# Self-attention start-up: split input and weight loads, a separate staging buffer for the output projection weight, and layer-norm statistics spread over the set-up work

A Trainium2 kernel in raw Bass, reviewed for correctness before it was run.

## The reference

~~~python
import numpy as np
import jax
import jax.numpy as jnp
def _softmax(x, axis=-1):
    return jax.nn.softmax(x, axis=axis)
def _gelu(x):
    return jax.nn.gelu(x, approximate=True)
def _silu(x):
    return jax.nn.silu(x)
def _sigmoid(x):
    return jax.nn.sigmoid(x)
def _layernorm(x, axis=-1, eps=1e-05):
    m = jnp.mean(x, axis=axis, keepdims=True)
    v = jnp.var(x, axis=axis, keepdims=True)
    return (x - m) / jnp.sqrt(v + eps)
def _scatter_add(tgt, idx, src, axis=0):
    return tgt.at[idx].add(src)
def _segment_sum(src, seg, n):
    return jax.ops.segment_sum(src, seg, n)
kernel_name = 'mk_decoder_preln_d1_seqx_r8_92bb44'
def setup_inputs(seed: int=0):
    np.random.seed(seed)
    _w = jnp.asarray
    def _rec_inputs():
        import jax
        import jax.numpy as jnp
        _rk = jax.random.key(seed)
        x = -0.0003929 + 0.9999 * jax.random.normal(jax.random.fold_in(_rk, 1), (8, 256, 256), jnp.float32)
        _lenS = 256 - jax.random.randint(jax.random.fold_in(_rk, 7), (8,), 0, max(1, 256 // 4) + 1, jnp.int32)
        _lenS2 = 64 - jax.random.randint(jax.random.fold_in(_rk, 8), (8,), 0, max(1, 64 // 4) + 1, jnp.int32)
        _ctx_1024P = jax.random.normal(jax.random.fold_in(_rk, 11), (8, 16, 128), jnp.float32)
        _ctx_1024c = jax.random.dirichlet(jax.random.fold_in(_rk, 511), 0.3 * jnp.ones((16,), jnp.float32), (8, 64))
        _ctx_1024t = jnp.einsum('bsk,bkd->bsd', _ctx_1024c, _ctx_1024P)
        _ctx_1024t = _ctx_1024t * jax.lax.rsqrt(jnp.mean(jnp.square(_ctx_1024t)) + 1e-12) * 0.953939
        ctx_1024 = -0.000494167 + 1.00018 * (_ctx_1024t + 0.3 * jax.random.normal(jax.random.fold_in(_rk, 611), (8, 64, 128), jnp.float32))
        _validS = jnp.arange(256)[None, :] < _lenS[:, None]
        _validS2 = jnp.arange(64)[None, :] < _lenS2[:, None]
        _causal = jnp.tril(jnp.ones((256, 256), dtype=bool))
        mask_BxS2_bf1 = jnp.ones((8, 64), dtype=bool)
        return (x, ctx_1024, mask_BxS2_bf1)
    x, ctx_1024, mask_BxS2_bf1 = _rec_inputs()
    def _L0_attn_setup():
        import jax, jax.numpy as jnp
        import numpy as np
        B, S, HID = (1, 512, 256)
        NH, NKV, D = (16, 4, 128)
        QPG = NH // NKV
        GROUP = (QPG + 2) * D
        TOTAL = NKV * GROUP
        key = jax.random.key(seed)
        k0, k1, k2 = jax.random.split(key, 3)
        x = jax.random.normal(k0, (B, S, HID), dtype=jnp.float32)
        weight_qkv = jax.random.normal(k1, (TOTAL, HID), dtype=jnp.float32) * 0.02
        weight_proj = jax.random.normal(k2, (HID, NH * D), dtype=jnp.float32) * 0.02
        return {'x': x, 'weight_qkv': weight_qkv, 'weight_proj': weight_proj}
    _L0_attn_all = _L0_attn_setup()
    _L0_attn_in = {k: v for k, v in _L0_attn_all.items() if k in ('weight_qkv', 'weight_proj')}
    del _L0_attn_all
    def _L0_xattn_setup():
        import jax, jax.numpy as jnp
        import numpy as np
        N_HEADS = 16
        N_KV_HEADS = 8
        HEAD_DIM = 128
        D_TEXT = 256
        D_VISION = 128
        GROUPS = N_HEADS // N_KV_HEADS
        key = jax.random.key(seed)
        ks = jax.random.split(key, 6)
        B, T_text, T_vis = (4, 256, 72)
        text_hidden = jax.random.normal(ks[0], (B, T_text, D_TEXT), dtype=jnp.float32)
        vision_tokens = jax.random.normal(ks[1], (B, T_vis, D_VISION), dtype=jnp.float32)
        vision_mask = jnp.ones((B, T_vis), dtype=bool)
        s = 0.02
        Wq = jax.random.normal(ks[2], (D_TEXT, N_HEADS * HEAD_DIM), dtype=jnp.float32) * s
        Wk = jax.random.normal(ks[3], (D_VISION, N_KV_HEADS * HEAD_DIM), dtype=jnp.float32) * s
        Wv = jax.random.normal(ks[4], (D_VISION, N_KV_HEADS * HEAD_DIM), dtype=jnp.float32) * s
        Wo = jax.random.normal(ks[5], (N_HEADS * HEAD_DIM, D_TEXT), dtype=jnp.float32) * s
        return {'text_hidden': text_hidden, 'vision_tokens': vision_tokens, 'vision_mask': vision_mask, 'Wq': Wq, 'Wk': Wk, 'Wv': Wv, 'Wo': Wo}
    _L0_xattn_all = _L0_xattn_setup()
    _L0_xattn_in = {k: v for k, v in _L0_xattn_all.items() if k in ('Wq', 'Wk', 'Wv', 'Wo')}
    del _L0_xattn_all
    def _L0_ffn_setup():
        import jax, jax.numpy as jnp
        import numpy as np
        NUM_EXPERTS = 8
        TOP_K = 2
        EMB = 256
        MLP = 512
        B, S = (4, 128)
        key = jax.random.key(seed)
        ks = jax.random.split(key, 5)
        scale_x = 1.0
        return {'x': jax.random.normal(ks[0], (B, S, EMB), dtype=jnp.float32), 'gate_kernel': jax.random.normal(ks[1], (EMB, NUM_EXPERTS), dtype=jnp.float32) / np.sqrt(EMB), 'w0_kernel': jax.random.normal(ks[2], (NUM_EXPERTS, EMB, MLP), dtype=jnp.float32) / np.sqrt(EMB), 'w1_kernel': jax.random.normal(ks[3], (NUM_EXPERTS, EMB, MLP), dtype=jnp.float32) / np.sqrt(EMB), 'wo_kernel': jax.random.normal(ks[4], (NUM_EXPERTS, MLP, EMB), dtype=jnp.float32) / np.sqrt(MLP)}
    _L0_ffn_all = _L0_ffn_setup()
    _L0_ffn_in = {k: v for k, v in _L0_ffn_all.items() if k in ('gate_kernel', 'w0_kernel', 'w1_kernel', 'wo_kernel')}
    del _L0_ffn_all
    return {'x': x, 'ctx_1024': ctx_1024, 'mask_BxS2_bf1': mask_BxS2_bf1, 'L0_attn_weight_qkv': _L0_attn_in['weight_qkv'], 'L0_attn_weight_proj': _L0_attn_in['weight_proj'], 'L0_xattn_Wq': _L0_xattn_in['Wq'], 'L0_xattn_Wk': _L0_xattn_in['Wk'], 'L0_xattn_Wv': _L0_xattn_in['Wv'], 'L0_xattn_Wo': _L0_xattn_in['Wo'], 'L0_ffn_gate_kernel': _L0_ffn_in['gate_kernel'], 'L0_ffn_w0_kernel': _L0_ffn_in['w0_kernel'], 'L0_ffn_w1_kernel': _L0_ffn_in['w1_kernel'], 'L0_ffn_wo_kernel': _L0_ffn_in['wo_kernel']}
def reference(x, ctx_1024, mask_BxS2_bf1, L0_attn_weight_qkv, L0_attn_weight_proj, L0_xattn_Wq, L0_xattn_Wk, L0_xattn_Wv, L0_xattn_Wo, L0_ffn_gate_kernel, L0_ffn_w0_kernel, L0_ffn_w1_kernel, L0_ffn_wo_kernel):
    import jax
    import jax.numpy as jnp
    def _L0_attn_ref(x, weight_qkv, weight_proj):
        import jax, jax.numpy as jnp
        import numpy as np
        B, S, HID = (1, 512, 256)
        NH, NKV, D = (16, 4, 128)
        QPG = NH // NKV
        GROUP = (QPG + 2) * D
        TOTAL = NKV * GROUP
        b, s, _ = x.shape
        qkv = jnp.einsum('bsh,ph->bsp', x, weight_qkv).reshape(b, s, NKV, GROUP)
        q = qkv[..., :QPG * D].reshape(b, s, NKV, QPG, D)
        k = qkv[..., QPG * D:(QPG + 1) * D]
        v = qkv[..., (QPG + 1) * D:]
        scale = 1.0 / jnp.sqrt(jnp.float32(D))
        scores = jnp.einsum('bsgqd,btgd->bgqst', q, k) * scale
        causal = jnp.tril(jnp.ones((s, s), dtype=bool))
        scores = jnp.where(causal, scores, jnp.finfo(scores.dtype).min)
        attn = jax.nn.softmax(scores, axis=-1)
        out = jnp.einsum('bgqst,btgd->bsgqd', attn, v)
        out = out.reshape(b, s, NH * D)
        return jnp.einsum('bse,he->bsh', out, weight_proj)
    def _L0_xattn_ref(text_hidden, vision_tokens, vision_mask, Wq, Wk, Wv, Wo):
        import jax, jax.numpy as jnp
        import numpy as np
        N_HEADS = 16
        N_KV_HEADS = 8
        HEAD_DIM = 128
        D_TEXT = 256
        D_VISION = 128
        GROUPS = N_HEADS // N_KV_HEADS
        B, T_text, _ = text_hidden.shape
        T_vis = vision_tokens.shape[1]
        scale = jnp.float32(np.sqrt(HEAD_DIM))
        q = (text_hidden @ Wq).reshape(B, T_text, N_HEADS, HEAD_DIM).transpose(0, 2, 1, 3)
        k = (vision_tokens @ Wk).reshape(B, T_vis, N_KV_HEADS, HEAD_DIM).transpose(0, 2, 1, 3)
        v = (vision_tokens @ Wv).reshape(B, T_vis, N_KV_HEADS, HEAD_DIM).transpose(0, 2, 1, 3)
        k = jnp.repeat(k, GROUPS, axis=1)
        v = jnp.repeat(v, GROUPS, axis=1)
        scores = jnp.einsum('bhtd,bhsd->bhts', q, k) / scale
        mask = vision_mask[:, None, None, :]
        scores = jnp.where(mask, scores, -jnp.inf)
        attn = jax.nn.softmax(scores, axis=-1)
        attn = jnp.nan_to_num(attn, nan=0.0)
        out = jnp.einsum('bhts,bhsd->bhtd', attn, v)
        out = out.transpose(0, 2, 1, 3).reshape(B, T_text, N_HEADS * HEAD_DIM)
        return out @ Wo
    def _L0_ffn_ref(x, gate_kernel, w0_kernel, w1_kernel, wo_kernel):
        import jax, jax.numpy as jnp
        import numpy as np
        NUM_EXPERTS = 8
        TOP_K = 2
        EMB = 256
        MLP = 512
        B, S = (4, 128)
        gate_logits = jnp.einsum('bsd,de->bse', x, gate_kernel)
        top_k_weights, top_k_indices = jax.lax.top_k(gate_logits, TOP_K)
        top_k_weights = jax.nn.softmax(top_k_weights.astype(jnp.float32), axis=-1).astype(x.dtype)
        one_hot = jax.nn.one_hot(top_k_indices, NUM_EXPERTS, dtype=x.dtype)
        combine = jnp.einsum('bsk,bske->bse', top_k_weights, one_hot)
        h0 = jnp.einsum('bsd,edm->bsem', x, w0_kernel)
        h1 = jnp.einsum('bsd,edm->bsem', x, w1_kernel)
        inter = jax.nn.silu(h0) * h1
        out = jnp.einsum('bse,bsem,emd->bsd', combine, inter, wo_kernel)
        return out
    x = x + _L0_attn_ref(_layernorm(x, axis=-1), L0_attn_weight_qkv, L0_attn_weight_proj)
    x = x + _L0_xattn_ref(_layernorm(x, axis=-1), ctx_1024, mask_BxS2_bf1, L0_xattn_Wq, L0_xattn_Wk, L0_xattn_Wv, L0_xattn_Wo)
    x = x + _L0_ffn_ref(_layernorm(x, axis=-1), L0_ffn_gate_kernel, L0_ffn_w0_kernel, L0_ffn_w1_kernel, L0_ffn_wo_kernel)
    return x
_drawn_inputs = setup_inputs
def setup_inputs(seed=0):
    import zlib
    import numpy as np
    out = dict(_drawn_inputs(seed))
    spreads = {}
    factors = {'L0_xattn_Wq': 4.371, 'L0_xattn_Wk': 3.76}
    for name, (base, spread) in spreads.items():
        noise = np.random.default_rng([zlib.crc32(name.encode()), seed]).standard_normal(out[name].shape)
        drawn = base * np.exp(spread * noise) if base else spread * noise
        out[name] = jnp.asarray(drawn.astype(out[name].dtype))
    for name, factor in factors.items():
        out[name] = (out[name] * factor).astype(out[name].dtype)
    return out
~~~

## The kernel before

This version passed the check below.

Parts that the change does not touch are left out, as marked.

~~~python
from contextlib import ExitStack
import concourse.bass as bass
from concourse import mybir
F32 = mybir.dt.float32
F32R = mybir.dt.float32r
BF16 = mybir.dt.bfloat16
I32 = mybir.dt.int32
U8 = mybir.dt.uint8
ALU = mybir.AluOpType
ACT = mybir.ActivationFunctionType
AX_X = mybir.AxisListType.X
P = 128
EPS = 1e-5
NEG = -1e30
BIG = 3e38
class Split:
    def __init__(self, hi, lo):
        self.hi, self.lo = hi, lo
    def __getitem__(self, at):
        return Split(self.hi[at], self.lo[at])
    def view(self, pattern, **sizes):
        return Split(self.hi.rearrange(pattern, **sizes), self.lo.rearrange(pattern, **sizes))
# ... lines 23 to 26 left out
class Uses:
    def __init__(self, first, body, quiet=()):
# ... lines 29 to 43 left out
        self.bank = {(part, name): bank for part, steps in enumerate((first, body)) for name, bank in steps}
    def count_full(self, p, name):
        if p is None:
            return self.full[0, name]
        return p * self.per_full[self.bank[1, name]] + self.full[1, name]
    def count_freed(self, p, name):
        if p is None:
            return self.freed[0, name]
        return p * self.per_freed[self.bank[1, name]] + self.freed[1, name]
    def bank_of(self, p, name):
        return self.bank[0 if p is None else 1, name]
class Common:
    pass
def self_attention(nc, cm, w_qkv, w_proj):
    B, S, HID, NT, D, HC = cm.B, cm.S, cm.HID, cm.NT, P, cm.HC
    NH = w_proj.shape[1] // D
    NKV = (w_qkv.shape[0] // D - NH) // 2
    QPG = NH // NKV
    NR = NH + 2 * NKV
    PAIRS, TP, TT = cm.PAIRS, cm.TP, cm.TT
    SCALE = float(D) ** -0.5
    UNITS = 2 * NH
    CW = P + 2 * P
    x_all, ident, bank = cm.x_all, cm.ident, cm.bank
    with ExitStack() as ctx:
        def sb(name, shape, dt=F32):
            return ctx.enter_context(nc.sbuf_tensor(name, shape, dt))
        def split(name, shape):
            return Split(sb(name + "_hi", shape, F32R), sb(name + "_lo", shape, F32R))
        def sem(name):
            return cm.sems.enter_context(nc.semaphore("a_" + name))
        causal = sb("causal", [P, CW])
        WqkvT = split("WqkvT", [P, HC, NR * D])
        WprojT = split("WprojT", [P, NH, HID])
        xn = sb("xn", [P, TT, HID])
        xnT = split("xnT", [P, HC, TP])
        kT = split("kT", [P, NKV, TP])
        v = split("v", [P, TT, NKV * D])
        qT = split("qT", [P, 2, TP])
        oT = split("oT", [P, 2, TP])
        pT = split("pT", [P, 2, CW])
        masked = sb("masked", [P, 2, CW])
        prob = sb("prob", [P, 3, CW])
        negmax = sb("negmax", [P, 4, 2])
        rowsum = sb("rowsum", [P, 4, 2])
        rinv = sb("rinv", [P, 4, 2])
        stage = sb("stage", [P, NR * HID])
        ln_stats = sb("ln_stats", [P, NT, 6])
        ln_mv = sb("ln_mv", [P, NT, 2])
        ln_var = sb("ln_var", [P, NT])
        ln_rstd = sb("ln_rstd", [P, NT])
        minus_half = sb("minus_half", [P, NT])
        full = {n: sem("full_" + n) for n in bank}
        half = {n: sem("half_" + n) for n in bank}
        free = {n: sem("free_" + n) for n in bank}
        x_loaded = sem("x_loaded")
        w_loaded = [sem(f"w_loaded{i}") for i in range(2)]
        ident_made = sem("ident_made")
        mask_made = sem("mask_made")
        stats_done = sem("stats_done")
        half_made = sem("half_made")
        var_ready = sem("var_ready")
        rstd_ready = sem("rstd_ready")
        xn_ready = sem("xn_ready")
        masked_ready = sem("masked_ready")
        exp_done = sem("exp_done")
        rinv_ready = sem("rinv_ready")
        prob_ready = sem("prob_ready")
        x_updated = sem("x_updated")
        setup_banks = ("q", "t", "s0", "s1", "o0")
        stage_qkv = stage[:].rearrange("p (r k) -> p r k", k=HID)
        stage_proj = stage[:, 0:2 * NH * D].rearrange("p (j e) -> p j e", j=2)
        fills = []
        for c in range(HC):
            for r in range(0, NR, 4):
                fills.append((WqkvT[:, c, r * P:(r + 4) * P],
                              [stage_qkv[:, r + i, c * P:(c + 1) * P] for i in range(4)]))
        QKV_FILLS = len(fills)
        for h in range(0, NH, 2):
            fills.append((WprojT[:, h:h + 2, :],
                          [stage_proj[:, i % 2, (h + i // 2) * P:(h + i // 2 + 1) * P] for i in range(4)]))
        setup = [(("w", i), setup_banks[i % len(setup_banks)]) for i in range(len(fills))]
        front = ([(("xt", c), "q") for c in range(HC)] + [(("k", g), ("q", "o0")[g % 2]) for g in range(NKV)]
                 + [(("v", t), ("s0", "s1")[t % 2]) for t in range(TT)] + [(("q", 0), "q")])
        body = []
        LAST = UNITS + 6
        for s in range(LAST):
            if s < UNITS:
                body.append((("scores", s), ("s0", "s1")[s % 2]))
                if s % 2 == 0 and s // 2 + 1 < NH:
                    body.append((("q", s // 2 + 1), "q"))
                if s >= 5 and s % 2 == 1 and (s - 5) // 2 < NH - 2:
                    body.append((("o", (s - 5) // 2), ("o0", "o1")[(s - 5) // 2 % 2]))
            if s >= 7 and s % 2 == 1 and (s - 7) // 2 < NH:
                body.append((("proj", (s - 7) // 2), None))
            if 0 <= s - 2 < UNITS:
# ... lines 140 to 150 left out
        body.append((("residual",), None))
        real = [(n, b) for n, b in body if b]
        uses = Uses(setup + front, [((n[1:] if n[0] == "next" else n), b) for n, b in real], quiet=("scores",))
        w_qkv_v = w_qkv.rearrange("(r p) k -> p r k", p=P)
        w_proj_v = w_proj.rearrange("(j p) e -> p j e", p=P)
        x_v = cm.x.rearrange("b (t p) k -> p (b t) k", p=P)
        def dst_of(name):
            what, i = name
            return {"w": lambda: (fills[i][0], 512), "xt": lambda: (xnT[:, i, :], TP), "k": lambda: (kT[:, i, :], TP),
                    "v": lambda: (v[:, i, :], NKV * D), "q": lambda: (qT[:, i % 2, :], TP),
                    "t": lambda: (pT[:, i % 2, :], CW), "o": lambda: (oT[:, i % 2, :], TP)}[what]()
        def passes(eng, run):
            with eng.Fori(0, PAIRS - 1) as p:
                for name, _ in body:
                    run(p, name)
            for name, _ in body:
                if not name[0].startswith("next"):
                    run(PAIRS - 1, name)
        with nc.Block() as block:
            @block.sync
            def _(sp):
                sp.dma_start(stage_qkv, w_qkv_v).then_inc(w_loaded[0], 16)
                sp.dma_start(x_all[:], x_v).then_inc(x_loaded, 16)
                at = ("w", QKV_FILLS - 1)
                sp.wait_ge(full[uses.bank_of(None, at)], uses.count_full(None, at))
                sp.dma_start(stage_proj, w_proj_v).then_inc(w_loaded[1], 16)
            @block.gpsimd
            def _(pool):
                pool.memset(ident[:], 0.0).then_inc(ident_made, 1)
                pool.memset(causal[:], 0.0).then_inc(mask_made, 1)
                pool.wait_ge(ident_made, 1)
                pool.affine_select(out=ident[:], in_=ident[:], compare_op=ALU.not_equal, fill=1.0, base=0,
                                   pattern=[[-1, P]], channel_multiplier=1).then_inc(ident_made, 1)
                pool.wait_ge(mask_made, 1)
                for at in (0, 2 * P):
                    pool.affine_select(out=causal[:, at:at + P], in_=causal[:, at:at + P], compare_op=ALU.is_ge,
                                       fill=NEG, base=0, pattern=[[-1, P]], channel_multiplier=1)\
                        .then_inc(mask_made, 1)
                pool.memset(minus_half[:], -0.5).then_inc(half_made, 1)
                pool.wait_ge(half_made, 1)
                pool.wait_ge(var_ready, 1)
                pool.tensor_tensor(ln_rstd[:], ln_var[:], minus_half[:], ALU.pow).then_inc(rstd_ready, 1)
                def run(p, name):
                    if name[0] != "scores":
                        return
                    u = name[1]
                    pool.wait_ge(rinv_ready, p * UNITS + (u + 1))
                    for i, (a, b) in enumerate(((0, P), (P, CW))):
                        pool.tensor_tensor(prob[:, u % 3, a:b], prob[:, u % 3, a:b],
                                           rinv[:, u % 4, i:i + 1].to_broadcast([P, b - a]), ALU.mult)\
                            .then_inc(prob_ready, 1)
                passes(pool, run)
            @block.scalar
            def _(act):
                def high(p, name):
                    n = uses.bank_of(p, name)
                    dst, width = dst_of(name)
                    act.wait_ge(full[n], uses.count_full(p, name))
                    act.activation(dst.hi, bank[n][:, 0:width], ACT.Copy).then_inc(half[n], 1)
                for name, _ in setup + front:
                    high(None, name)
                def run(p, name):
                    if name[0] == "next":
# ... lines 214 to 223 left out
                                           bias=negmax[:, s % 4, i:i + 1],
                                           accum_out=rowsum[:, s % 4, i:i + 1]).then_inc(exp_done, 1)
                passes(act, run)
            @block.vector
            def _(dve):
                def low(p, name):
                    n = uses.bank_of(p, name)
                    dst, width = dst_of(name)
                    src = bank[n][:, 0:width]
                    if len(dst.lo.shape) == 3:
                        src = src.rearrange("p (a b) -> p a b", a=dst.lo.shape[1])
                    dve.wait_ge(half[n], uses.count_freed(p, name))
                    dve.tensor_tensor(dst.lo, src, dst.hi.bitcast(F32), ALU.subtract).then_inc(free[n], 1)
                def normalize(p, t):
                    xt = x_all[:, bass.ds(p * TT + t, 1), :].rearrange("p a k -> p (a k)")
                    mu = ln_mv[:, bass.ds(p * TT + t, 1), 0]
                    rs = ln_rstd[:, bass.ds(p * TT + t, 1)]
                    dve.tensor_scalar(xn[:, t, :], xt, mu, rs, ALU.subtract, ALU.mult).then_inc(xn_ready, 1)
                def invert(p, s):
                    dve.wait_ge(exp_done, p * 2 * UNITS + 2 * (s + 1))
                    dve.reciprocal(rinv[:, s % 4, :], rowsum[:, s % 4, :]).then_inc(rinv_ready, 1)
                dve.wait_ge(x_loaded, 16)
                for t in range(NT):
                    dve.bn_stats(ln_stats[:, t, :], x_all[:, t, :]).then_inc(stats_done, 1)
                for t in range(NT):
                    dve.wait_ge(stats_done, t + 1)
                    dve.bn_aggr(ln_mv[:, t, :], ln_stats[:, t, :]).then_inc(stats_done, 1)
                dve.wait_ge(stats_done, 2 * NT)
                dve.tensor_scalar(ln_var[:], ln_mv[:, :, 1], EPS, None, ALU.add).then_inc(var_ready, 1)
                for name, _ in setup:
                    low(None, name)
                dve.wait_ge(rstd_ready, 1)
                for t in range(TT):
                    normalize(0, t)
                for name, _ in front:
                    low(None, name)
                dve.wait_ge(mask_made, 3)
                def run(p, name):
                    if name[0] == "next":
                        low(p, name[1:])
                    elif name[0] == "next_xn":
                        normalize(p + 1, name[1])
                    elif name[0] in ("q", "o"):
                        low(p, name)
                    elif name[0] == "scores":
                        s = name[1]
                        n = uses.bank_of(p, name)
                        dve.wait_ge(full[n], uses.count_full(p, name))
                        if s == 0:
                            dve.tensor_copy(rinv[:, 3, :], ident[:, 0:2])
                        else:
                            invert(p, s - 1)
                        for i, (a, b) in enumerate(((0, P), (P, CW))):
                            dve.tensor_tensor_reduce(masked[:, s % 2, a:b], bank[n][:, a:b], causal[:, a:b],
                                                     -SCALE, BIG, ALU.add, ALU.min, negmax[:, s % 4, i:i + 1])\
                                .then_inc(masked_ready, 1)
                    elif name[0] == "t":
                        low(p, name)
                    elif name[0] == "residual":
                        for j, n in enumerate(("y0", "y1")):
                            dve.wait_ge(full[n], p + 1)
                            xt = x_all[:, bass.ds(p * TT + 2 * j, 2), :]
                            dve.tensor_tensor(xt, bank[n][:].rearrange("p (t k) -> p t k", t=2), xt, ALU.add)\
# ... lines 287 to 291 left out
            def _(pe):
                def wait_free(p, name):
# ... lines 294 to 299 left out
                    else:
                        pe.wait_ge(free[n], uses.count_freed(p, name) - (name[0] != "scores"))
                def fill(p, name):
                    what, i = name
                    n = uses.bank_of(p, name)
                    wait_free(p, name)
                    if what == "w":
                        for j, src in enumerate(fills[i][1]):
                            ins = pe.transpose(bank[n][:, j * P:(j + 1) * P], src, ident[:])
                    elif what == "xt":
                        for t in range(TT):
                            ins = pe.transpose(bank[n][:, t * P:(t + 1) * P], xn[:, t, i * P:(i + 1) * P], ident[:])
                    elif what == "v":
                        for c in range(HC):
                            wv = WqkvT.view("p c (g i d) -> p c g i d", g=NKV, d=D)[:, c, :, QPG + 1, :]
                            ins = mm3(pe, bank[n][:].rearrange("p (g d) -> p g d", g=NKV),
                                      xnT[:, c, i * P:(i + 1) * P], wv, c == 0, c == HC - 1)
                    else:
                        col = {"k": (i * (QPG + 2) + QPG) * D, "q": ((i // QPG) * (QPG + 2) + i % QPG) * D}[what]
                        for c in range(HC):
                            ins = mm3(pe, bank[n][:], WqkvT[:, c, col:col + D], xnT[:, c, :], c == 0, c == HC - 1)
                    ins.then_inc(full[n], 1)
                def wait_copied(p, name):
                    pe.wait_ge(free[uses.bank_of(p, name)], uses.count_freed(p, name))
                pe.wait_ge(ident_made, 2)
                for name, _ in setup:
                    if name == ("w", 0):
                        pe.wait_ge(w_loaded[0], 16)
                    if name == ("w", QKV_FILLS):
                        pe.wait_ge(w_loaded[1], 16)
                    fill(None, name)
                for name, _ in setup[-len(setup_banks):]:
                    wait_copied(None, name)
                pe.wait_ge(xn_ready, TT)
                for name, _ in front:
                    if name == ("k", 0):
                        wait_copied(None, ("xt", 0))
                        wait_copied(None, ("xt", 1))
                    fill(None, name)
                for name, _ in front[HC:]:
                    wait_copied(None, name)
                def run(p, name):
                    what = name[0]
                    if what == "next":
                        if name == ("next", "xt", 0):
                            pe.wait_ge(xn_ready, p * TT + 2 * TT)
                        if name == ("next", "k", 0):
                            wait_copied(p, ("xt", 0))
                            wait_copied(p, ("xt", 1))
                        fill(p, name[1:])
                        if name == ("next", "q", 0):
# ... lines 351 to 354 left out
                    elif what == "scores":
# ... lines 356 to 362 left out
                        if u == 0:
                            pe.wait_ge(free["q"], uses.count_freed(p, ("q", 1)) - 1)
                        mm3(pe, bank[n][:, 0:P], qT[:, h % 2, b * S:b * S + P], kT[:, g, b * S:b * S + P], True, True)
                        mm3(pe, bank[n][:, P:CW], qT[:, h % 2, b * S + P:b * S + S], kT[:, g, b * S:b * S + S],
                            True, True).then_inc(full[n], 1)
                    elif what == "t":
                        u = name[1]
                        pe.wait_ge(prob_ready, p * 2 * UNITS + 2 * (u + 1))
                        wait_free(p, name)
                        for j in range(3):
                            ins = pe.transpose(bank["t"][:, j * P:(j + 1) * P], prob[:, u % 3, j * P:(j + 1) * P],
                                               ident[:])
                        ins.then_inc(full["t"], 1)
                    elif what == "pv":
                        u = name[1]
# ... lines 378 to 387 left out
                        if b == 1:
                            ins.then_inc(full[n], 1)
                    elif what == "proj":
                        h = name[1]
                        wait_copied(p, ("o", h))
                        for t in range(TT):
# ... lines 394 to 397 left out
                            if h == NH - 1 and t % 2 == 1:
                                ins.then_inc(full[y], 1)
                passes(pe, run)
class Order:
# ... lines 402 to 418 left out
    def who(self, p, name):
        return self.at[0 if p is None else 1, name][3]
    def full(self, p, name):
        return self._count(p, name, 0)
    def half(self, p, name):
# ... lines 424 to 428 left out
def cross_attention(nc, cm, ctx_in, mask, Wq, Wk, Wv, Wo):
    HID, NT, HC, PAIRS, TP, TT, S = cm.HID, cm.NT, cm.HC, cm.PAIRS, cm.TP, cm.TT, cm.S
    D = P
    S2, DV = ctx_in.shape[1:]
    NH = Wq.shape[1] // D
    NG = Wk.shape[1] // D
    KP = 2 * S2
    SCALE = float(D) ** -0.5
    HALF = NH // 2 * S2
    NJ = NH * S2 // P
    x_all, ident, bank = cm.x_all, cm.ident, cm.bank
    with ExitStack() as ctx:
        def sb(name, shape, dt=F32, at=ctx):
            return at.enter_context(nc.sbuf_tensor("b_" + name, shape, dt))
        def split(name, shape):
            return Split(sb(name + "_hi", shape, F32R), sb(name + "_lo", shape, F32R))
        def sem(name):
            return cm.sems.enter_context(nc.semaphore("b_" + name))
# ... lines 447 to 455 left out
        M = split("M", [P, HC, 2, NH, S2])
        VW = split("VW", [P, NG, 2, HID])
# ... lines 458 to 552 left out
        with nc.Block() as block:
            @block.sync
            def _(sp):
                sp.dma_start(mask_u8[:], mask.rearrange("(a b) s -> a (b s)", a=1)).then_inc(small_loaded, 16)
                sp.dma_start(ctx_sb[:], ctx_in.rearrange("(p b) s d -> (b s) p d", b=2)).then_inc(small_loaded, 16)
                sp.dma_start(stage[:], Wq.rearrange("(c p) n -> p c n", p=P)).then_inc(wq_loaded, 16)
                sp.dma_start(wk[:], Wk).then_inc(kv_loaded, 16)
                sp.dma_start(wv[:], Wv).then_inc(kv_loaded, 16)
                sp.dma_start(wo[:], Wo.rearrange("(h p) n -> p h n", p=P)).then_inc(wo_loaded, 16)
                def run(p, name):
                    if name[0] != "move":
                        return
                    g0 = NG // 2 * name[1]
                    at = ("vw", g0 + 3)
                    sp.wait_ge(free[order.bank(p, at)], order.free(p, at))
                    for src, dst in ((VWs.hi, VW.hi), (VWs.lo, VW.lo)):
                        for b in range(2):
# ... lines 570 to 575 left out
            def _(pool):
                pool.memset(minus_half[:], -0.5).then_inc(consts, 1)
                pool.memset(ones_bf[:], 1.0).then_inc(consts, 1)
                def power(count, slot):
                    pool.wait_ge(consts, 2)
                    pool.wait_ge(var_ready, count)
                    pool.tensor_tensor(ln_rstd[:, slot, :], ln_var[:], minus_half[:], ALU.pow).then_inc(rstd_ready, 1)
                power(1, 0)
                def run(p, name):
# ... lines 585 to 594 left out
            def _(act):
                def copy_out(p, name):
                    who = order.who(p, name)
                    if who in ("both", "act"):
                        n = order.bank(p, name)
                        dst, src = dst_of(name)
                        act.wait_ge(full[n], order.full(p, name))
                        act.activation(dst.hi if who == "both" else dst, src, ACT.Copy)\
                            .then_inc(half[n] if who == "both" else free[n], 1)
# ... lines 604 to 617 left out
            def _(dve):
                def copy_out(p, name):
# ... lines 620 to 625 left out
                    elif who == "dve":
                        dst, src = dst_of(name)
                        dve.wait_ge(full[n], order.full(p, name))
                        dve.tensor_copy(dst, src).then_inc(free[n], 1)
                def tile(p, t):
                    return x_all[:, bass.ds(p * TT + t, 1), :].rearrange("p a k -> p (a k)")
                def layer_norm_stats(p, q):
                    for t in range(TT):
                        dve.bn_stats(ln_stats[:, t, :], tile(p, t)).then_inc(stats_done, 1)
                    dve.wait_ge(stats_done, q * 2 * TT + TT)
                    dve.tensor_copy(ln_var[:, 0:1], ln_stats[:, 0, 0:1])
                    for t in range(TT):
                        dve.bn_aggr(ln_mv[:, 0, t, :], ln_stats[:, t, :]).then_inc(stats_done, 1)
                    dve.wait_ge(stats_done, q * 2 * TT + 2 * TT)
                    dve.tensor_scalar(ln_var[:], ln_mv[:, 0, :, 1], EPS, None, ALU.add).then_inc(var_ready, 1)
                def normalize(p, q):
                    dve.wait_ge(rstd_ready, q + 1)
                    for t in range(TT):
                        dve.tensor_scalar(xn[:, t, :], tile(p, t), ln_mv[:, 0, t, 0:1], ln_rstd[:, 0, t:t + 1],
# ... lines 645 to 648 left out
                dve.wait_ge(mask_ready, 1)
                dve.tensor_scalar(bias_bf[:], mask_bf[:], -1.0, -NEG, ALU.add, ALU.mult).then_inc(mask_ready, 1)
                dve.wait_ge(full["y0"], 1)
                dve.tensor_copy(keep[:], bank["y0"][:, 0:PAIRS]).then_inc(free["y0"], 1)
                dve.wait_ge(free["y0"], 1)
# ... lines 654 to 659 left out
                def run(p, name):
# ... lines 661 to 668 left out
                    elif name[0] == "s" and name[2] == 1:
# ... lines 670 to 673 left out
                        for j in range(2):
                            n = order.bank(p, ("s", t, j))
                            dve.wait_ge(full[n], order.full(p, ("s", t, j)))
                            dve.tensor_reduce(rowmax[:, t % 2, j * heads:(j + 1) * heads], banks[j], AX_X, ALU.max)\
                                .then_inc(max_ready, 1)
                        if t >= 2:
                            for j in range(2):
                                n = order.bank(p, ("t", t - 2, j))
                                dve.wait_ge(full[n], order.full(p, ("t", t - 2, j)))
                        for j in range(2):
                            n = order.bank(p, ("s", t, j))
# ... lines 685 to 689 left out
                    elif name[0] == "sum":
                        t = name[1]
                        dve.wait_ge(exp_done, p * TT + (t + 1))
                        dve.tensor_reduce(rowsum[:, t % 2, :], prob[:, t % 2, :].rearrange("p (h s) -> p h s", s=S2),
                                          AX_X, ALU.add).then_inc(sum_ready, 1)
                        dve.wait_ge(sum_ready, p * TT + (t + 1))
                        dve.reciprocal(rinv[:, t % 2, :], rowsum[:, t % 2, :]).then_inc(rinv_ready, 1)
                    elif name[0] == "y":
                        t = name[1]
                        dve.wait_ge(full["y0"], order.full(p, name))
                        dve.tensor_tensor(tile(p, t), bank["y0"][:, 0:HID], tile(p, t), ALU.add)\
                            .then_inc(y_added, 1)
                passes(dve, run)
            @block.tensor
            def _(pe):
# ... lines 705 to 719 left out
                def fill(p, name):
# ... lines 721 to 746 left out
                    elif what == "vw":
                        ins = pe.matmul(bank[n][:], vT[:, i, :], wo[:, 2 * i:2 * i + 2, :].rearrange("p h n -> p (h n)"),
                                        start=True, stop=True, skip_group_check=True)
                    ins.then_inc(full[n], 1)
                pe.wait_ge(mask_ready, 2)
                pe.wait_ge(consts, 2)
                for p in range(PAIRS):
                    ins = pe.matmul(bank["y0"][:, p:p + 1], mask_bf[:, p * KP:(p + 1) * KP], ones_bf[:, 0:1],
                                    start=True, stop=True, skip_group_check=True)
                ins.then_inc(full["y0"], 1)
                pe.wait_ge(wq_loaded, 16)
                for name, _, _ in setup[1:]:
# ... lines 759 to 776 left out
                def run(p, name):
# ... lines 778 to 781 left out
                    elif what == "s":
# ... lines 783 to 793 left out
                        pe.matmul(bank[n][:].rearrange("p (h s) -> p h s", s=S2), ones_bf[:, :], bias,
                                  start=False, stop=True, skip_group_check=True).then_inc(full[n], 1)
                    elif what == "vw":
                        fill(p, name)
                    elif what == "t":
# ... lines 799 to 802 left out
                        for i in range(4):
                            at = (4 * j + i) * P
                            ins = pe.transpose(bank[n][:, i * P:(i + 1) * P], prob[:, t % 2, at:at + P], ident[:])
                        ins.then_inc(full[n], 1)
                    elif what == "y":
                        t = name[1]
# ... lines 809 to 814 left out
                        for j in range(NJ):
                            ins = mm3(pe, bank["y0"][:, 0:HID], pT[:, t % 2, j, :], VW[:, j, b, :],
                                      j == 0, j == NJ - 1)
                        ins.then_inc(full["y0"], 1)
                passes(pe, run)
def feed_forward(nc, cm, gate, w0, w1, wo, xn_rows, y_rows, out):
    E, HID, MLP = w0.shape
    NT, HC = cm.NT, cm.HC
    MC = MLP // P
    GT = 4
    NG = NT // GT
    TOKENS = NT * P
    TILES = (y_rows.shape[0] - 2 * TOKENS) // P
    NEVER = -3e38
    WN = HC * MLP
    x_all, ident, bank = cm.x_all, cm.ident, cm.bank
    H0_BANKS, H1_BANKS, XT_BANK, IT_BANK, Y_BANK = ("q", "t"), ("s0", "s1"), "o0", "o1", "y0"
    def sem(name):
        return cm.sems.enter_context(nc.semaphore("c_" + name))
    with ExitStack() as ctx:
        def sb(name, shape, dt=F32, scope=ctx):
            return scope.enter_context(nc.sbuf_tensor("f_" + name, shape, dt))
# ... lines 837 to 843 left out
        W = Split(sb("W_hi", [P, 2 * E, WN], F32R), sb("W_lo", [P, 2 * E, WN], F32R))
# ... lines 845 to 915 left out
        POOL_SPLITS = (0, 3, 6, 9, 12, 15)
        DVE_SPLITS = tuple(i for i in range(2 * E) if i not in POOL_SPLITS)
        SPLITS_EARLY = 12
        PEEL = 3
        LAST = TILES - 1
# ... lines 921 to 950 left out
        with nc.Block() as block:
            @block.sync
            def _(sp):
                sp.dma_start(gate_w[:], gate.rearrange("(c p) e -> p c e", p=P)).then_inc(gate_loaded, 16)
                for i in range(2 * E):
                    w = (w0, w1)[i % 2][i // 2]
                    sp.dma_start(W.lo[:, i, :].bitcast(F32).rearrange("p (c n) -> p c n", c=HC),
                                 w.rearrange("(c p) n -> p c n", p=P)).then_inc(w_loaded[i], 16)
                for e in range(E):
                    sp.dma_start(Wo[:, e, :, :], wo[e].rearrange("(c p) n -> p c n", p=P)).then_inc(wo_loaded, 16)
                view = xn_rows.rearrange("(t p) k -> p t k", p=P)
                for g in range(NG):
                    sp.wait_ge(xn_ready, GT * (g + 1))
                    sp.dma_start(view[:, GT * g:GT * (g + 1), :], xn[:, GT * g:GT * (g + 1), :])\
                        .then_inc(xn_stored, 16)
                load_results(sp, 0)
                view = out.rearrange("b (t p) k -> p (b t) k", p=P)
                for g in range(NG):
                    sp.wait_ge(added, 2 * GT * (g + 1))
                    sp.dma_start(view[:, GT * g:GT * (g + 1), :], x_all[:, GT * g:GT * (g + 1), :])\
                        .then_inc(stored, 16)
                sp.wait_ge(stored, 16 * NG)
            @block.gpsimd
            def _(pool):
                pool.memset(minus_half[:], -0.5).then_inc(consts, 1)
                for g in range(NG):
                    if g == 0:
                        pool.wait_ge(consts, 1)
                    pool.wait_ge(var_ready, g + 1)
                    at = slice(GT * g, GT * (g + 1))
                    pool.tensor_tensor(ln_rstd[:, at], ln_var[:, at], minus_half[:, at], ALU.pow)\
                        .then_inc(rstd_ready, 1)
                pool.memset(zero[:], 0.0).then_inc(consts, 1)
                pool.memset(move[:], 0).then_inc(consts, 1)
# ... lines 985 to 1031 left out
            def _(act):
                def split_hi(i):
                    act.wait_ge(w_loaded[i], 16)
                    act.activation(W.hi[:, i, :], W.lo[:, i, :].bitcast(F32), ACT.Copy).then_inc(w_hi, 1)
                for g in range(NG):
# ... lines 1037 to 1067 left out
            def _(dve):
                def layer_norm_stats(g):
                    for t in range(GT * g, GT * (g + 1)):
                        dve.bn_stats(ln_stats[:, t, :], x_all[:, t, :]).then_inc(stats_done, 1)
                    dve.wait_ge(stats_done, 2 * GT * g + GT)
                    for t in range(GT * g, GT * (g + 1)):
                        dve.bn_aggr(ln_mv[:, t, :], ln_stats[:, t, :]).then_inc(stats_done, 1)
                    dve.wait_ge(stats_done, 2 * GT * (g + 1))
                    at = slice(GT * g, GT * (g + 1))
                    dve.tensor_scalar(ln_var[:, at], ln_mv[:, at, 1], EPS, None, ALU.add).then_inc(var_ready, 1)
                def normalize(g):
                    dve.wait_ge(rstd_ready, g + 1)
                    for t in range(GT * g, GT * (g + 1)):
                        dve.tensor_scalar(xn[:, t, :], x_all[:, t, :], ln_mv[:, t, 0:1], ln_rstd[:, t:t + 1],
# ... lines 1082 to 1098 left out
                for k in range(2):
# ... lines 1100 to 1112 left out
                    if k == 0:
                        dve.scalar_tensor_tensor(logits[:], onehot[0][:], NEVER, logits[:], ALU.mult, ALU.add)\
                            .then_inc(routed, 1)
                dve.tensor_tensor(taken[:], onehot[0][:], onehot[1][:], ALU.add).then_inc(taken_ready, 1)
                dve.tensor_tensor(gap[:], top[1][:], top[0][:], ALU.subtract).then_inc(gap_ready, 1)
                dve.wait_ge(ranks_full, 1)
                dve.tensor_tensor(tiles_cmp[:], bank["t"][:, 0:E].unsqueeze(2).to_broadcast([P, E, NT]), steps_of[:],
                                  ALU.is_gt).then_inc(routed, 1)
                dve.wait_ge(routed, 14)
                dve.tensor_reduce(tiles[:], tiles_cmp[:], AX_X, ALU.add).then_inc(routed, 1)
                dve.wait_ge(routed, 15)
                dve.tensor_tensor(tile_sums[:], tiles[:].unsqueeze(1).to_broadcast([P, E, E]), before[:], ALU.mult)\
                    .then_inc(routed, 1)
                dve.wait_ge(routed, 16)
                dve.tensor_reduce(start[:], tile_sums[:], AX_X, ALU.add).then_inc(routed, 1)
                dve.wait_ge(routed, 17)
                dve.scalar_tensor_tensor(slot[:], start[:].unsqueeze(1).to_broadcast([P, NT, E]), float(P),
# ... lines 1130 to 1325 left out
def decoder_layer(nc, x, ctx_in, mask, w_qkv, w_proj, Wq, Wk, Wv, Wo, gate, w0, w1, wo, out):
# ... lines 1327 to 1334 left out
    with ExitStack() as ctx:
        cm.sems = ctx
        cm.bank = {n: ctx.enter_context(nc.psum_tensor("bank_" + n, [P, 512], F32))
                   for n in ("q", "t", "s0", "s1", "o0", "o1", "y0", "y1")}
        cm.x_all = ctx.enter_context(nc.sbuf_tensor("x_all", [P, cm.NT, cm.HID], F32))
        cm.ident = ctx.enter_context(nc.sbuf_tensor("ident", [P, P], F32))
        E, TOP_K, tokens = w0.shape[0], 2, cm.NT * P
        tiles = TOP_K * cm.NT + E - 1
        xn_rows = nc.dram_tensor("xn_rows", [tokens, cm.HID], F32).ap()
        y_rows = nc.dram_tensor("y_rows", [TOP_K * tokens + tiles * P, cm.HID], F32).ap()
# ... lines 1345 to 1347 left out
_INS = ['x', 'ctx_1024', 'mask_BxS2_bf1', 'L0_attn_weight_qkv', 'L0_attn_weight_proj', 'L0_xattn_Wq', 'L0_xattn_Wk',
        'L0_xattn_Wv', 'L0_xattn_Wo', 'L0_ffn_gate_kernel', 'L0_ffn_w0_kernel', 'L0_ffn_w1_kernel',
        'L0_ffn_wo_kernel']
_OUTS = [((8, 256, 256), 'float32')]
def kernel(**inputs):
# ... lines 1353 to 1358 left out
    for name in _INS:
# ... lines 1360 to 1363 left out
        args.append(nc.dram_tensor(f"in_{name}_dram", a.shape, _mybir.dt.from_np(a.dtype), kind="ExternalInput").ap())
    for i, (shape, dtype) in enumerate(_OUTS):
        dt = _mybir.dt.from_np(_np.dtype(dtype))
        args.append(nc.dram_tensor(f"out_{i}_dram", shape, dt, kind="ExternalOutput").ap())
# ... lines 1368 to 1371 left out
~~~

## The change

The change shortens the start of the self-attention block. The first batch pair of x is loaded first, and the QKV weight arrives in three parts, each with its own semaphore. The projection weight gets its own staging buffer, placed on bytes that kT takes over later, so its load no longer waits for the QKV transposes. Layer-norm statistics are computed first for the four tiles of the first pair. Those for the other twelve tiles run between the copies of the front section, and the second half of rstd is awaited only before the next pair is normalized.

~~~diff
--- before.py
+++ after.py
@@ -76,8 +76,10 @@
         WqkvT = split("WqkvT", [P, HC, NR * D])
         WprojT = split("WprojT", [P, NH, HID])
         xn = sb("xn", [P, TT, HID])
         xnT = split("xnT", [P, HC, TP])
+        with ExitStack() as early:
+            stage_proj = early.enter_context(nc.sbuf_tensor("stage_proj", [P, 2, NH * D], F32))
         kT = split("kT", [P, NKV, TP])
         v = split("v", [P, TT, NKV * D])
         qT = split("qT", [P, 2, TP])
         oT = split("oT", [P, 2, TP])
@@ -92,13 +94,15 @@
         ln_mv = sb("ln_mv", [P, NT, 2])
         ln_var = sb("ln_var", [P, NT])
         ln_rstd = sb("ln_rstd", [P, NT])
         minus_half = sb("minus_half", [P, NT])
+        W_PARTS = 3
         full = {n: sem("full_" + n) for n in bank}
         half = {n: sem("half_" + n) for n in bank}
         free = {n: sem("free_" + n) for n in bank}
         x_loaded = sem("x_loaded")
-        w_loaded = [sem(f"w_loaded{i}") for i in range(2)]
+        x_rest_loaded = sem("x_rest_loaded")
+        w_loaded = [sem(f"w_loaded{i}") for i in range(W_PARTS + 1)]
         ident_made = sem("ident_made")
         mask_made = sem("mask_made")
         stats_done = sem("stats_done")
         half_made = sem("half_made")
@@ -111,12 +115,11 @@
         prob_ready = sem("prob_ready")
         x_updated = sem("x_updated")
         setup_banks = ("q", "t", "s0", "s1", "o0")
         stage_qkv = stage[:].rearrange("p (r k) -> p r k", k=HID)
-        stage_proj = stage[:, 0:2 * NH * D].rearrange("p (j e) -> p j e", j=2)
         fills = []
-        for c in range(HC):
-            for r in range(0, NR, 4):
+        for r in range(0, NR, 4):
+            for c in range(HC):
                 fills.append((WqkvT[:, c, r * P:(r + 4) * P],
                               [stage_qkv[:, r + i, c * P:(c + 1) * P] for i in range(4)]))
         QKV_FILLS = len(fills)
         for h in range(0, NH, 2):
@@ -168,13 +171,15 @@
                     run(PAIRS - 1, name)
         with nc.Block() as block:
             @block.sync
             def _(sp):
-                sp.dma_start(stage_qkv, w_qkv_v).then_inc(w_loaded[0], 16)
-                sp.dma_start(x_all[:], x_v).then_inc(x_loaded, 16)
-                at = ("w", QKV_FILLS - 1)
-                sp.wait_ge(full[uses.bank_of(None, at)], uses.count_full(None, at))
-                sp.dma_start(stage_proj, w_proj_v).then_inc(w_loaded[1], 16)
+                sp.dma_start(x_all[:, 0:TT, :], x_v[:, 0:TT, :]).then_inc(x_loaded, 16)
+                part = NR // W_PARTS
+                for i in range(W_PARTS):
+                    at = slice(i * part, (i + 1) * part)
+                    sp.dma_start(stage_qkv[:, at, :], w_qkv_v[:, at, :]).then_inc(w_loaded[i], 16)
+                sp.dma_start(stage_proj[:], w_proj_v).then_inc(w_loaded[W_PARTS], 16)
+                sp.dma_start(x_all[:, TT:, :], x_v[:, TT:, :]).then_inc(x_rest_loaded, 16)
             @block.gpsimd
             def _(pool):
                 pool.memset(ident[:], 0.0).then_inc(ident_made, 1)
                 pool.memset(causal[:], 0.0).then_inc(mask_made, 1)
@@ -187,10 +192,12 @@
                                        fill=NEG, base=0, pattern=[[-1, P]], channel_multiplier=1)\
                         .then_inc(mask_made, 1)
                 pool.memset(minus_half[:], -0.5).then_inc(half_made, 1)
                 pool.wait_ge(half_made, 1)
-                pool.wait_ge(var_ready, 1)
-                pool.tensor_tensor(ln_rstd[:], ln_var[:], minus_half[:], ALU.pow).then_inc(rstd_ready, 1)
+                for i, at in enumerate((slice(0, TT), slice(TT, NT))):
+                    pool.wait_ge(var_ready, i + 1)
+                    pool.tensor_tensor(ln_rstd[:, at], ln_var[:, at], minus_half[:, at], ALU.pow)\
+                        .then_inc(rstd_ready, 1)
                 def run(p, name):
                     if name[0] != "scores":
                         return
                     u = name[1]
@@ -241,28 +248,44 @@
                     dve.tensor_scalar(xn[:, t, :], xt, mu, rs, ALU.subtract, ALU.mult).then_inc(xn_ready, 1)
                 def invert(p, s):
                     dve.wait_ge(exp_done, p * 2 * UNITS + 2 * (s + 1))
                     dve.reciprocal(rinv[:, s % 4, :], rowsum[:, s % 4, :]).then_inc(rinv_ready, 1)
+                def stats(t):
+                    dve.bn_stats(ln_stats[:, t, :], x_all[:, t, :]).then_inc(stats_done, 1)
+                def mean_and_variance(tiles):
+                    dve.wait_ge(stats_done, tiles[0] + tiles[-1] + 1)
+                    for t in tiles:
+                        dve.bn_aggr(ln_mv[:, t, :], ln_stats[:, t, :]).then_inc(stats_done, 1)
+                    dve.wait_ge(stats_done, 2 * tiles[-1] + 2)
+                    at = slice(tiles[0], tiles[-1] + 1)
+                    dve.tensor_scalar(ln_var[:, at], ln_mv[:, at, 1], EPS, None, ALU.add).then_inc(var_ready, 1)
                 dve.wait_ge(x_loaded, 16)
-                for t in range(NT):
-                    dve.bn_stats(ln_stats[:, t, :], x_all[:, t, :]).then_inc(stats_done, 1)
-                for t in range(NT):
-                    dve.wait_ge(stats_done, t + 1)
-                    dve.bn_aggr(ln_mv[:, t, :], ln_stats[:, t, :]).then_inc(stats_done, 1)
-                dve.wait_ge(stats_done, 2 * NT)
-                dve.tensor_scalar(ln_var[:], ln_mv[:, :, 1], EPS, None, ALU.add).then_inc(var_ready, 1)
-                for name, _ in setup:
+                for t in range(TT):
+                    stats(t)
+                mean_and_variance(range(TT))
+                for i, (name, _) in enumerate(setup):
                     low(None, name)
-                dve.wait_ge(rstd_ready, 1)
-                for t in range(TT):
-                    normalize(0, t)
-                for name, _ in front:
+                    if i == 1:
+                        dve.wait_ge(rstd_ready, 1)
+                        for t in range(TT):
+                            normalize(0, t)
+                others = list(range(TT, NT))
+                for i, (name, _) in enumerate(front):
                     low(None, name)
+                    if i >= 1:
+                        if i == 1:
+                            dve.wait_ge(x_rest_loaded, 16)
+                        steps = len(front) - 1
+                        for t in others[(i - 1) * len(others) // steps:i * len(others) // steps]:
+                            stats(t)
+                mean_and_variance(others)
                 dve.wait_ge(mask_made, 3)
                 def run(p, name):
                     if name[0] == "next":
                         low(p, name[1:])
                     elif name[0] == "next_xn":
+                        if name[1] == 0:
+                            dve.wait_ge(rstd_ready, 2)
                         normalize(p + 1, name[1])
                     elif name[0] in ("q", "o"):
                         low(p, name)
                     elif name[0] == "scores":
@@ -322,12 +345,13 @@
                 def wait_copied(p, name):
                     pe.wait_ge(free[uses.bank_of(p, name)], uses.count_freed(p, name))
                 pe.wait_ge(ident_made, 2)
                 for name, _ in setup:
-                    if name == ("w", 0):
-                        pe.wait_ge(w_loaded[0], 16)
-                    if name == ("w", QKV_FILLS):
-                        pe.wait_ge(w_loaded[1], 16)
+                    i = name[1]
+                    if i == QKV_FILLS:
+                        pe.wait_ge(w_loaded[W_PARTS], 16)
+                    elif i < QKV_FILLS and i % (QKV_FILLS // W_PARTS) == 0:
+                        pe.wait_ge(w_loaded[i // (QKV_FILLS // W_PARTS)], 16)
                     fill(None, name)
                 for name, _ in setup[-len(setup_banks):]:
                     wait_copied(None, name)
                 pe.wait_ge(xn_ready, TT)
~~~

## The check

The check is the build for the chip, then a run in the instruction-level simulator with its race detector on. The run must end, and the outputs must be finite and agree with the reference within bounds. The ways it can end:

A. it passes
B. a data race: two accesses to the same memory (SBUF, PSUM or DRAM) that nothing orders, a PSUM bank conflict among them
C. a semaphore race: a wait that different increments can meet, or an increment or clear that is not ordered with a wait and can change what the wait sees
D. deadlock or hang: instructions wait on each other for ever, whether the build finds the cycle, the simulator stops, or the run times out
E. NaN or inf turns up in an output or on the way
F. wrong values: finite, but they differ from the reference by more than the check allows
G. a read of memory that was never written or still holds another tile's data, or an access out of bounds
H. the build refuses the kernel: no space, an operand or instruction that the hardware rules do not allow, or a check of the builder such as low-precision accumulation
I. the chip stops the program with an error

## The review, before the run

Sizes: NT=16, TT=4, TP=512, PAIRS=4, NH=16, NKV=4, NR=24, HC=2.

**stage_proj after its scope closes (least trusted).** `with ExitStack() as early` ends before `kT = split(...)`, so later tensors reuse the bytes.
- stage_proj is 2·2048·4 = 16 KiB per partition. kT_hi and kT_lo are 4·512·4 = 8 KiB each, so with stack-like reuse kT covers it exactly. The peak size does not grow.
- The writer is the DMA on `w_loaded[W_PARTS]`. It is issued at the start of the first block, when nothing else touches those bytes.
- The readers are the PE transposes of fills 12 to 19, behind `pe.wait_ge(w_loaded[W_PARTS], 16)` at i == QKV_FILLS.
- The next writers are ACT (kT.hi) and DVE (kT.lo) for `("k", g)`. ACT waits on `full` of the k matmul, which PE issues after every setup transpose. PE has also passed `wait_copied` on the last five setup fills by then. DVE waits on `half`, which follows ACT.
- Only the last transpose of a fill increments `full`. The old code relied on the same PE program order when its DMA overwrote `stage` after one such wait.
- The `at=` and `scope=` arguments of the other `sb` helpers suggest that short-lived allocations are already in use.

**Weight parts.** The fill loop is now r outer, c inner, so fills 0–3 read rows 0–7, fills 4–7 rows 8–15 and fills 8–11 rows 16–23. `part` = 8, and PE waits at i = 0, 4, 8 on w_loaded[0], [1], [2]. The old c-outer order would have broken this; the new order matches. Each fill keeps its destination and sources together, and the bank sequence and `Uses` counts are unchanged.

**x_all.** DVE reads tiles 0–3 after `x_loaded` and tiles 4–15 only after `x_rest_loaded`, awaited at front index 1. Each semaphore has one DMA. SP no longer waits on anything, so it cannot hold up this wait.

**stats_done.**
- Four bn_stats give 4, and the first wait is 0+3+1 = 4. Four bn_aggr give 8, and the wait is 2·3+2 = 8.
- Twelve more bn_stats give 20, and the wait is 4+15+1 = 20. Twelve bn_aggr give 32, and the wait is 32.
- All increments come from DVE in program order.

**Coverage of the other tiles.** front has 2+4+4+1 = 11 entries, so steps = 10. The slices `(i-1)*12//10 : i*12//10` for i = 1..10 tile 0..12 without gap or repeat.

**var_ready and rstd_ready.** Pool waits for 1, then 2, and writes ln_rstd[0:4], then [4:16]. DVE waits rstd_ready 1 before `normalize(0, t)`. It waits 2 at `next_xn` 0, which should lead the next_xn group in the omitted body lines. Pool's second write follows var_ready 2, which DVE raises after the first normalization. The constant wait inside `Fori` is harmless.

**Deadlock.**
- DVE's rstd wait at setup index 1 needs only Pool, and Pool needs only var_ready, already raised.
- PE can run ahead over five banks, then waits for DVE copies that do not depend on later PE work.
- PE's `xn_ready` wait is met during setup.
- Pool's second wait is met before DVE enters its passes, and none of Pool's products is needed between.

**Other points.**
- xn is written once before PE reads it, behind `xn_ready` ≥ 4. Later passes keep their old order.
- ln_mv is read after the stats_done waits. The ln_var slices written and read concurrently are disjoint.
- Shapes agree: stage_proj [128, 2, 2048] against `(j p) e -> p j e`, and ln_mv[:, at, 1] against ln_var[:, at].
- Three semaphores are added.
- The arithmetic is the same, so the numerics are unchanged.

Chances: A 0.90, B 0.03, C 0.01, D 0.01, E 0.005, F 0.01, G 0.01, H 0.02, I 0.005.

Forecast: A.

## The result

The version passed the check.

## Which parts matter

Each of these was run through the same check:

- the change without its part at lines 245 to 260 (from `dve.wait_ge(x_loaded, 16)`) of the kernel before: read memory that it had not written, or went out of bounds ("RuntimeError: Attempt to read data for sbuf tensor x_all (id: 6) accessed memory that's uninitialized")
- the change without its part at lines 265 to 329 (from `normalize(p + 1, name[1])`) of the kernel before: produced NaN or inf ("NonfiniteError: bank_s0 has 65536 nan elements, 100%")

## Why

**Waiting for the part that is read.** The first run with a part left out restores the old DVE prologue. It waits on `x_loaded` and then runs `bn_stats` over all 16 tiles. In the new version `x_loaded` covers only `x_all[:, 0:TT, :]`, four tiles, and `x_all[:, TT:, :]` is the last DMA that SP issues. That run stopped at "Attempt to read data for sbuf tensor x_all (id: 6) accessed memory that's uninitialized".

The complete version calls `stats(t)` for tiles 4 to 15 only after `dve.wait_ge(x_rest_loaded, 16)`. Had that run gone further, the single `var_ready` increment could not have satisfied Pool's wait for 2. The earlier error hid that.

**The weight waits on PE.** The second run drops a range that holds both the `rstd_ready` wait of 2 and the new waits in the PE set-up loop. PE then waits for `w_loaded[0]` before fill 0 and for `w_loaded[1]` before fill 12. `w_loaded[1]` now stands for rows 8–15 of the QKV weight. Nothing waits for rows 16–23 or for `stage_proj`, and fills 4–7 read rows 8–15 with no wait for them.

The run reported `bank_s0` as 100% NaN. Fill 12 is the first projection fill, and 12 % 5 = 2 picks `"s0"`. Fills 2, 7 and 17 use that bank too, but fill 2 is behind `w_loaded[0]`, and fill 6, in bank `"t"`, reads the same rows as fill 7 just before it. If the report names the first bad fill, PE most likely read `stage_proj` before its load landed, while the QKV parts happened to be in time. The run does not prove which fill it was, and it does not test the `rstd_ready` wait alone.

**Fill order.** In the complete version `for r in range(0, NR, 4):` is the outer loop, so fills 0–3, 4–7 and 8–11 use rows 0–7, 8–15 and 16–23. PE waits at 0, 4 and 8. With the old c-outer order, fill 2 would read rows 8–11 after waiting only for part 0 (not run).

**stage_proj on bytes used again.** It needs 16 KiB per partition, and `kT` hi and lo need 8 KiB each, so they cover it exactly if the allocator gives the freed bytes out again at once. Its readers are fills 12 to 19. Later in PE's order come `wait_copied` on the last five set-up fills, then the k matmuls. ACT writes `kT.hi` only after `full` of a k matmul, and DVE writes `kT.lo` after `half`.

`xn` and `xnT` are allocated before the `early` scope. This matters for `xn`: DVE now writes it at set-up index 1, well before PE has finished reading `stage_proj`. Had `xn` been allocated after the scope, on the same bytes, `normalize(0, t)` could have overwritten the weight (not run).

**Counts.** `stats_done` goes 4, 8, 20, 32, and the waits are 4, 8, 20, 32. `others[(i - 1) * len(others) // steps:...]`, with 12 tiles and 10 steps, takes each tile once. Pool's waits of 1 and 2 on `var_ready` meet exactly two increments.

**No circular wait.** PE's `pe.wait_ge(xn_ready, TT)` stands after all set-up fills. DVE raises `xn_ready` at set-up index 1, behind the first load of x, its own statistics, the copies of fills 0 and 1 and Pool's first power. None of these depends on that PE wait.

**Not settled.** The addresses the allocator chose are not printed, and part of the body is left out. The pass shows that this arrangement works; it does not show that each wait is necessary.

## On a chip

The Trainium skill's page on DMA bandwidth and descriptors says that DMAs in flight from one issuing engine need not complete in order, and that two DMAs sharing a semaphore can satisfy a wait early. The code gives each of the six loads its own semaphore and waits for the full 16, so that hazard is closed by construction. Nothing shown covers a chip run or whether the start became faster.

## The review in hindsight

The forecast was right. The steps that decided it were matching the new r-outer fill order to the three weight parts ("The old c-outer order would have broken this; the new order matches") and tying `x_rest_loaded` to tiles 4–15. The first run with a part left out failed on the missing wait for the rest of x. The second removed the PE waits for the weight parts together with the `rstd_ready` wait of 2, and its NaN fits the missing PE waits.

One condition was used without being named. The review cleared `stage_proj` by following the writers of `kT`, but it did not say that `xn` must lie outside the reused bytes. Its writer moved to set-up index 1, ahead of the projection fills. The declaration of `xn` above the `early` scope closes this, and the review's size count of `kT` covers the rest if reuse is stack-like. Its caution about that address assumption was fair, since the allocator's addresses are not printed.

## What to carry to other kernels

When one load is split into several, list every reader of the old buffer and check that it waits for the semaphore of the part it indexes; an old wait on a semaphore whose meaning has changed still builds and can let the reader run early. Both runs with a part left out kept old waits against the new loads: one read unwritten memory and the other produced NaN. When a wait must show that one particular load in flight has landed, give that load its own semaphore and wait for its full count, as the DMA page advises.
